# A change to a kernel

A Trainium2 kernel in raw Bass. Each change is traced through the code before it is run; then its result is given, and at the end why.

## The inputs

The reference program's inputs, by name, type and shape:

~~~text
x: float32 [2, 1024, 256]
ctx_1024: float32 [2, 154, 256]
L0_xattn_ln1_g: float32 [256]
L0_xattn_ln1_b: float32 [256]
L0_xattn_sa_wq: float32 [256, 256]
L0_xattn_sa_bq: float32 [256]
L0_xattn_sa_wk: float32 [256, 256]
L0_xattn_sa_bk: float32 [256]
L0_xattn_sa_wv: float32 [256, 256]
L0_xattn_sa_bv: float32 [256]
L0_xattn_sa_wo: float32 [256, 256]
L0_xattn_sa_bo: float32 [256]
L0_xattn_ln2_g: float32 [256]
L0_xattn_ln2_b: float32 [256]
L0_xattn_ca_wq: float32 [256, 256]
L0_xattn_ca_bq: float32 [256]
L0_xattn_ca_wk: float32 [256, 256]
L0_xattn_ca_bk: float32 [256]
L0_xattn_ca_wv: float32 [256, 256]
L0_xattn_ca_bv: float32 [256]
L0_xattn_ca_wo: float32 [256, 256]
L0_xattn_ca_bo: float32 [256]
L0_xattn_ln3_g: float32 [256]
L0_xattn_ln3_b: float32 [256]
L0_xattn_fc1_w: float32 [256, 1024]
L0_xattn_fc1_b: float32 [1024]
L0_xattn_fc2_w: float32 [1024, 256]
L0_xattn_fc2_b: float32 [256]
L1_xattn_Wq: float32 [256, 256]
L1_xattn_bq: float32 [256]
L1_xattn_Wk: float32 [256, 256]
L1_xattn_bk: float32 [256]
L1_xattn_Wv: float32 [256, 256]
L1_xattn_bv: float32 [256]
L1_xattn_W1: float32 [1024, 256]
L1_xattn_b1: float32 [1024]
L1_xattn_W2: float32 [256, 1024]
L1_xattn_b2: float32 [256]
L1_xattn_ln_g: float32 [256]
L1_xattn_ln_b: float32 [256]
~~~

## The kernel

This version passes the check below. Parts that the changes do not touch are left out, as marked.

~~~python
from contextlib import ExitStack
import numpy as np
import concourse.bass as bass
from concourse import mybir
F32 = mybir.dt.float32
BF16 = mybir.dt.bfloat16
I32 = mybir.dt.int32
ALU = mybir.AluOpType
ACT = mybir.ActivationFunctionType
AX = mybir.AxisListType
P = 128
B, LX, LY, E, H, FF = 2, 1024, 154, 256, 16, 1024
HD = E // H
CH = 512
NCHUNK = B * LX // CH
NT = CH // P
HG = 4
NHG = H // HG
KT = E // P
NM = FF // P
HH = H // KT
LYB = LY - P
LYP = 160
NPROD = 6
SROW = NPROD * HD
QPART = (0, 0, 1, 0, 1, 2)
KPART = (0, 1, 0, 2, 1, 0)
NEG = -1.0e30
EPS = 1e-5
SCALE = HD ** -0.5
RSQRT_GUESS = 0x5F3759DF
BIAS_ROWS = ("sa_bv", "sa_bo", "ca_bv", "ca_bo", "fc2_b", "l1_bv", "l1_b2")
COLS = {}
# ... lines 34 to 37 left out
NCOLS = sum(n for _, n in COLS.values())
NROW = 4
MASKW = 2 * P + P + 2 * P
def units(att, c):
    out = []
    if att == "sa":
        half = c % 2
        for t in range(NT):
            n = (t + 1) * P
            per = {1: 4, 2: 2, 3: 1, 4: 1}[t + 1]
            for h in range(0, HG, per):
                out.append([(t, h + i, half, n, 0, i * n) for i in range(per)])
            if half:
                for h in range(HG):
                    out.append([(t, h, 0, CH, 1, 0)])
    else:
        pairs = [(t, h) for h in range(HG) for t in range(NT)]
        for i in range(0, len(pairs), 3):
            out.append([(t, h, 0, LY, 0, LYP * j) for j, (t, h) in enumerate(pairs[i:i + 3])])
    return out
def groups(att, c):
    return list(range(NT * (c % 2 + 1))) if att == "sa" else ["A", "B"]
class Order(list):
    def __init__(self):
        super().__init__()
        self.waiting = None
        self.finishing = []
    def flush_fin(self):
        for it in self.finishing:
            self.append(("turn", *it))
        self.finishing = []
    def flush_pv(self):
        if self.waiting:
            att, c, hg, g = self.waiting
            self.append(("pv", att, c, hg, g))
            self.waiting = None
            if g == groups(att, c)[-1]:
                self.append(("evac", att, c, hg))
                self.finishing.append((att, c, hg))
                return
        self.flush_fin()
    def group(self, att, c, hg, g):
        self.append(("exp", att, c, hg, g))
        self.flush_pv()
        self.waiting = (att, c, hg, g)
    def drain(self):
        self.flush_pv()
        self.flush_fin()
def maxes(att, c, hg):
    return [("max", att, c, hg, u) for u in range(len(units(att, c)))] + [("row", att, c, hg)]
def cross(att, c):
    out = []
    for f in range(KT):
        out.append(("proj", "q" + att, c, f))
        hgs = (2 * f, 2 * f + 1)
        for hg in hgs:
            out += maxes(att, c, hg)
        for hg in hgs:
            out.append(("item", att, c, hg))
    out.append(("drain",))
    return out
def post(c):
    out = [("tr", "oT_sa", c, f) for f in range(KT)]
    out += [("wo", "sa", c, g) for g in range(NT // 2)]
    out += [("stats", "ln2", c)] + [("tr", "ln2", c, f) for f in range(KT)]
    out += cross("ca", c)
    out += [("tr", "oT_ca", c, f) for f in range(KT)]
    out += [("wo", "ca", c, g) for g in range(NT // 2)]
    out += [("stats", "ln3", c)] + [("tr", "ln3", c, f) for f in range(KT)]
    out += mlp(0, c)
    out += [("tr", "x3", c, f) for f in range(KT)]
    out += cross("la", c)
    out += [("addatt", c), ("stats", "ln4", c)] + [("tr", "ln4", c, f) for f in range(KT)]
    out += [("lnout", c)]
    out += mlp(1, c)
    out += [("store", c)]
    return out
def mlp(l, c):
    out = [("up", l, c, 0)]
    for m in range(1, NM):
        out += [("up", l, c, m), ("down", l, c, m - 1)]
    out += [("down", l, c, NM - 1)]
    out += [("res", l, c, g) for g in range(NT // 2)]
    return out
def prologue(c):
    out = [("load", c), ("stats", "ln1", c)] + [("tr", "ln1", c, f) for f in range(KT)]
    out += [("proj", "ks", c, f) for f in range(KT)]
    out += [("v", c, g) for g in range(NT // 2)]
    return out
def self_q(c):
    return [("proj", "qs", c, f) for f in range(KT)]
def order():
    o = Order()
    def emit(steps):
        for s in steps:
            if s[0] == "item":
                for g in groups(s[1], s[2]):
                    o.group(*s[1:], g)
            elif s[0] == "drain":
                o.drain()
            else:
                o.append(s)
    emit([("ctxk", l, f) for l in range(2) for f in range(KT)])
    emit([("ctxv", l, b) for l in range(2) for b in range(B)])
    for c in range(NCHUNK):
        emit(prologue(c) + self_q(c))
        emit(maxes("sa", c, 0))
        for hg in range(NHG):
            if hg + 1 < NHG:
                emit(maxes("sa", c, hg + 1))
            emit([("item", "sa", c, hg)])
        emit([("drain",)])
        emit(post(c))
    return list(o)
def build(nc, x, ctxT, sq, fcw, cols, rows, lnrow, ident, masks, trig, out):
    ORDER = order()
    nth, seen = {}, {}
    for s in ORDER:
        seen[s[0]] = seen.get(s[0], 0) + 1
        assert s not in nth, s
        nth[s] = seen[s[0]]
    chain_use, misc_use = {}, {}
    for s in ORDER:
        if s[0] in ("ctxk", "ctxv", "tr", "proj", "v", "wo"):
            chain_use[s] = len(chain_use)
# ... lines 163 to 167 left out
    with ExitStack() as ctx:
        def sb(name, shape, dt=F32):
            return ctx.enter_context(nc.sbuf_tensor(name, shape, dt))
        def psum(name):
            return ctx.enter_context(nc.psum_tensor(name, [P, 512], F32))
        def sem(name):
            return ctx.enter_context(nc.semaphore(name))
# ... lines 175 to 180 left out
        idb = sb("idb", [P, P], BF16)
        mask = sb("mask", [P, MASKW], BF16)
        maskw, maskt, maskb = mask[:, 0:2 * P], mask[:, 2 * P:3 * P], mask[:, 3 * P:5 * P]
# ... lines 184 to 187 left out
        KA = sb("KA", [SROW + 2, 2, H, CH], BF16)
        QA = sb("QA", [SROW + 2, H, CH], BF16)
        QC = sb("QC", [SROW + 2, HH, CH], BF16)
        KC = sb("KC", [SROW + 2, 2, H, B, LYP], BF16)
        V = sb("V", [P, 2, NT, H, HD + 1])
        VA = sb("VA", [P, 2, B, H, HD + 1])
        VB = sb("VB", [P, 2, B, NHG, HD + 1])
        probs = sb("probs", [P, 2, HG, CH])
# ... lines 196 to 214 left out
        NB = len(BIAS_ROWS) * E
# ... lines 216 to 219 left out
        ps_exp = [psum(f"ps_exp{i}") for i in range(2)]
# ... lines 221 to 235 left out
        s_exp_ready, s_exp_done = sem("exp_ready"), sem("exp_done")
# ... lines 237 to 239 left out
        s_p1, s_p3 = sem("part1_ready"), sem("parts_ready")
        s_put = {k: [sem(f"placed_{k}{f}") for f in range(KT)] for k in ("qs", "ks", "qc", "kc")}
# ... lines 242 to 246 left out
        def c0(name, i=0):
            return col[:, COLS[name][0] + i:COLS[name][0] + i + 1]
        def after_chain(eng, s):
            eng.wait_ge(s_chain_free[chain_use[s] % 2], chain_use[s] // 2 + 1)
        def after_misc(eng, s):
            eng.wait_ge(s_misc_free, misc_use[s] + 1)
        def operand(s):
            if s[0] == "ctxk":
                return "kc", s[2]
            return (s[1] if s[1] in ("qs", "ks") else "qc"), s[3]
        proj_nth, put_nth, item_nth, both_nth, grp_end, put_count, n_exps = {}, {}, {}, {}, {}, {}, 0
        for s in ORDER:
            if s[0] in ("proj", "ctxk"):
                proj_nth[s] = len(proj_nth) + 1
                put_count[operand(s)] = put_count.get(operand(s), 0) + 1
                put_nth[s] = put_count[operand(s)]
            elif s[0] == "row":
                item_nth[s[1:]] = len(item_nth) + 1
                if s[1] == "sa" and s[2] % 2:
                    both_nth[s[1:]] = len(both_nth) + 1
            elif s[0] == "exp":
                n_exps += 1 if s[4] == "B" else HG
                grp_end[s[1:]] = n_exps
        projs = sorted(proj_nth, key=proj_nth.get)
        def placed(eng, s):
            key, f = operand(s)
            eng.wait_ge(s_put[key][f], 16 * NPROD * (B if key == "kc" else 1) * put_nth[s])
        @block.sync
        def _(sp):
            sp.dma_start(idf[:, :], ident).then_inc(s_const, 16)
            sp.dma_start(cosT[:, :], trig[0]).then_inc(s_const, 16)
            sp.dma_start(sinT[:, :], trig[1]).then_inc(s_const, 16)
            sp.dma_start(col[:, :], cols).then_inc(s_cols, 16)
            sp.dma_start(cT, ctxT).then_inc(s_wctx, 16)
            for i, n in enumerate(("ca_wk", "ca_wv", "l1_wk", "l1_wv")):
                sp.dma_start(w_ctx[:, i], sq[n]).then_inc(s_wctx, 16)
            sp.dma_start(maskf, masks).then_inc(s_mask_in, 16)
            sp.dma_start(brow, rows).then_inc(s_rows_in, 16)
            for n in ("sa_wk", "sa_wv", "sa_wq"):
                sp.dma_start(w_sq[n][:, :, :], sq[n]).then_inc(s_wqkv, 16)
            def load(c):
                src = x[c // 2, (c % 2) * CH:(c % 2 + 1) * CH, :].rearrange("(t p) e -> p t e", p=P)
                sp.dma_start(xb[:, c % 2, :, :], src).then_inc(s_x[c % 2], 16)
            load(0)
            for n in ("sa_wo", "ca_wq", "ca_wo", "l1_wq"):
                sp.dma_start(w_sq[n][:, :, :], sq[n]).then_inc(s_wrest, 16)
            for l in range(2):
                sp.dma_start(w_up[l][:, :, :], fcw[2 * l]).then_inc(s_wrest, 16)
                sp.dma_start(w_down[l][:, :, :], fcw[2 * l + 1]).then_inc(s_wrest, 16)
            sp.dma_start(g4b4[:, :, :], lnrow).then_inc(s_wrest, 16)
            sp.wait_ge(s_bpart, 3)
            for i in range(3):
                sp.dma_start(bias3[i:i + 1, :, :], bpart[i]).then_inc(s_bmove, 16)
            for s in ORDER:
                k = s[0]
                if k == "load" and s[1] > 0:
                    c = s[1]
                    if c >= 2:
                        sp.wait_ge(s_stored[c % 2], 16 * (c // 2))
                    load(c)
                elif k in ("proj", "ctxk"):
                    i = proj_nth[s] % 2
                    sp.wait_ge(s_p3, proj_nth[s])
                    if k == "ctxk":
                        _, l, f = s
                        for g in range(NPROD):
                            for b in range(B):
                                sp.dma_start(KC[g * HD:(g + 1) * HD, l, f * HH:(f + 1) * HH, b, 0:LY],
                                             part[:, i, KPART[g], b * LY:(b + 1) * LY]).then_inc(s_put["kc"][f], 16)
                    else:
                        _, kind, c, f = s
                        key = operand(s)[0]
                        dst = {"qs": QA[:, f * HH:(f + 1) * HH, :], "ks": KA[:, c % 2, f * HH:(f + 1) * HH, :],
                               "qc": QC[:, :, :]}[key]
                        which = KPART if kind == "ks" else QPART
                        for g in range(NPROD):
                            sp.dma_start(dst[g * HD:(g + 1) * HD, :, :],
                                         part[:, i, which[g], :]).then_inc(s_put[key][f], 16)
                elif k == "row":
                    _, att, c, hg = s
                    n = item_nth[s[1:]]
                    after_misc(sp, s)
                    q, h0 = (QA, hg * HG) if att == "sa" else (QC, (hg % 2) * HG)
                    for i in range(2):
                        sp.dma_start(q[SROW + i:SROW + i + 1, h0:h0 + HG, :],
                                     mrow[:, n % NROW, i, :]).then_inc(s_mput[n % NROW], 16)
                elif k == "store":
                    c = s[1]
                    for g in range(NT // 2):
                        after_chain(sp, ("res", 1, c, g))
                    dst = out[c // 2, (c % 2) * CH:(c % 2 + 1) * CH, :].rearrange("(t p) e -> p t e", p=P)
                    sp.dma_start(dst, xb[:, c % 2, :, :]).then_inc(s_stored[c % 2], 16)
            for i in range(2):
                sp.wait_ge(s_stored[i], 16 * (NCHUNK // 2))
        @block.tensor
        def _(pe):
            pe.wait_ge(s_const, 48)
            pe.wait_ge(s_wctx, 80)
            n_max = [0]
            n_exp = [0]
            def chain_bank(s):
                n = chain_use[s]
                if n >= 2:
                    pe.wait_ge(s_chain_free[n % 2], n // 2)
                return ps_chain[n % 2]
            def misc_bank(s):
                n = misc_use[s]
                if n >= 1:
                    pe.wait_ge(s_misc_free, n)
                return ps_misc
            def add_bias(dst, name, m=P, start=True):
                i = BIAS_ROWS.index(name)
                pe.matmul(dst, ones3[0:3, 0:m], bias3[0:3, i, :], start=start, stop=False, skip_group_check=True)
            waited = set()
            def once(key, s, v):
                if key not in waited:
                    waited.add(key)
                    pe.wait_ge(s, v)
            for s in ORDER:
                k = s[0]
                if k == "ctxk":
                    _, l, f = s
                    bank = chain_bank(s)
                    for t in range(KT):
                        mm = pe.matmul(bank[:, 0:B * LY], w_ctx[:, 2 * l, t, f * P:(f + 1) * P], cT[:, t, :],
                                       start=(t == 0), stop=(t == KT - 1))
                    mm.then_inc(s_chain_ready, 1)
                elif k == "ctxv":
                    _, l, b = s
# ... lines 376 to 383 left out
                    for j in range(HG):
                        dst = bank[32 * j:32 * j + LYB, E:2 * E]
                        add_bias(dst, name, LYB, start=False)
                        for t in range(KT):
                            mm = pe.matmul(dst, cT[:, t, b * LY + P:(b + 1) * LY], w_ctx[:, 2 * l + 1, t, :],
                                           start=False, stop=(t == KT - 1), skip_group_check=True)
                    mm.then_inc(s_chain_ready, 1)
                elif k == "tr":
                    _, what, c, f = s
                    if what in ("ln1", "ln2", "ln3", "ln4"):
                        pe.wait_ge(s_xn, nth[("stats", what, c)])
                        src = xn
                    elif what == "x3":
# ... lines 397 to 404 left out
                    for t in range(NT):
                        mm = pe.transpose(bank[:, t * P:(t + 1) * P], src[:, t, f * P:(f + 1) * P], idf[:, :])
                    mm.then_inc(s_chain_ready, 1)
                elif k in ("proj", "v", "wo"):
                    what = "ln1" if k == "v" or (k == "proj" and s[1] in ("qs", "ks")) else None
# ... lines 410 to 431 left out
                    else:
                        for i in range(2):
# ... lines 434 to 436 left out
                            for t in range(KT):
                                mm = pe.matmul(dst, src[:, t, tok:tok + P], w[:, t, :],
                                               start=False, stop=(t == KT - 1), skip_group_check=True)
                    mm.then_inc(s_chain_ready, 1)
                elif k == "up":
                    _, l, c, m = s
                    after_chain(pe, ("tr", ("ln3", "ln4")[l], c, KT - 1))
                    bank = misc_bank(s)
                    for t in range(KT):
                        mm = pe.matmul(bank[:, :], w_up[l][:, t, m * P:(m + 1) * P], hT[:, 1, t, :],
                                       start=(t == 0), stop=(t == KT - 1))
                    mm.then_inc(s_misc_ready, 1)
                elif k == "down":
                    _, l, c, m = s
# ... lines 451 to 455 left out
                    for t in range(NT):
# ... lines 457 to 461 left out
                        if m == NM - 1 and t % 2:
                            mm.then_inc(s_chain_ready, 1)
                        elif t == NT - 1:
                            mm.then_inc(s_down, 1)
                elif k == "max":
                    _, att, c, hg, u = s
# ... lines 468 to 482 left out
                    for t, h, half, n, pt, at0 in unit:
# ... lines 484 to 496 left out
                        for a0, w0, mk in causal:
                            mm = pe.matmul(bank[:, at0 + a0:at0 + a0 + w0], idb[:, :], mk, start=False, stop=True)
                    mm.then_inc(s_max_ready, 1)
                elif k == "row":
                    n = item_nth[s[1:]]
                    _, att, c, hg = s
                    if s[1:] in both_nth:
                        pe.wait_ge(s_both, both_nth[s[1:]])
                    else:
                        pe.wait_ge(s_max_done, nth[("max", att, c, hg, len(units(att, c)) - 1)])
                    bank = misc_bank(s)
                    src = mcol[:, n % NROW, 0, :, :].rearrange("p h t -> p (h t)")
                    pe.transpose(bank[0:NT * HG, 0:P], src, idf[:, :]).then_inc(s_misc_ready, 1)
                elif k == "exp":
                    _, att, c, hg, g = s
                    if g == groups(att, c)[0]:
                        n = item_nth[(att, c, hg)]
                        pe.wait_ge(s_mput[n % NROW], 32 * ((n - 1) // NROW + 1))
                    l = int(att == "la")
                    for h in range(HG):
                        hh = hg * HG + h
                        if g == "B" and h:
                            pass
                        else:
                            if n_exp[0] >= 2:
                                pe.wait_ge(s_exp_done, n_exp[0] - 1)
                            bank = ps_exp[n_exp[0] % 2]
                            n_exp[0] += 1
                        if att == "sa":
                            r = g - NT * (c % 2)
                            q0 = max(r, 0) * P
                            mm = pe.matmul(bank[:, q0:CH], KA[:, g // NT, hh, (g % NT) * P:(g % NT + 1) * P],
                                           QA[:, hh, q0:CH], start=True, stop=(r < 0))
                            if r >= 0:
                                mm = pe.matmul(bank[:, q0:q0 + P], idb[:, :], maskt, start=False, stop=True)
                            mm.then_inc(s_exp_ready, 1)
                        elif g == "A":
                            causal = l and c % 2 == 0
                            q = QC[:, (hg % 2) * HG + h, :]
                            mm = pe.matmul(bank[:, :], KC[:, l, hh, c // 2, 0:P], q, start=True, stop=not causal)
                            if causal:
                                mm = pe.matmul(bank[:, 0:P], idb[:, :], maskt, start=False, stop=True)
                            mm.then_inc(s_exp_ready, 1)
                        else:
                            causal = l and c % 2 == 0
                            q = QC[:, (hg % 2) * HG + h, :]
                            mm = pe.matmul(bank[32 * h:32 * h + 32, :], KC[:, l, hh, c // 2, P:LYP], q,
                                           start=True, stop=not causal, skip_group_check=True)
                            if h == HG - 1:
                                if causal:
                                    mm = pe.matmul(bank[:, 0:2 * P], idb[:, :], maskb, start=False, stop=True,
                                                   skip_group_check=True)
                                mm.then_inc(s_exp_ready, 1)
                elif k == "pv":
                    _, att, c, hg, g = s
                    n = nth[s]
                    pe.wait_ge(s_exp_done, grp_end[(att, c, hg, g)])
                    first = g == groups(att, c)[0]
                    last = g == groups(att, c)[-1]
                    if first:
                        item = nth[("evac", att, c, hg)]
                        if item > 1:
                            pe.wait_ge(s_evac, item - 1)
                        if att == "sa":
                            for i in range(NT // 2):
                                after_chain(pe, ("v", c, i))
                    for h in range(HG):
# ... lines 564 to 573 left out
                        mm = pe.matmul(ps_o[p0:p0 + HD + 1, q0:CH], v, pr, start=first, stop=last,
                                       skip_group_check=True)
                    mm.then_inc(s_pv, 1)
                elif k == "turn":
                    n = nth[s]
                    pe.wait_ge(s_evac, n)
                    bank = misc_bank(s)
                    for t in range(NT):
                        mm = pe.transpose(bank[:, t * P:(t + 1) * P], osb[:, n % 2, t * P:(t + 1) * P], idf[:, :])
                    mm.then_inc(s_misc_ready, 1)
        @block.vector
        def _(dve):
            chain = [0]
            def link(ins):
                chain[0] += 1
                ins.then_inc(s_dve, 1)
                dve.wait_ge(s_dve, chain[0])
            dve.memset(ps_o[:, :], 0.0)
            dve.memset(KA[SROW:SROW + 2, :, :, :], 1.0).then_inc(s_ones, 1)
            dve.memset(KC[:, :, :, :, LY:LYP], 0.0).then_inc(s_ones, 1)
            dve.memset(KC[SROW:SROW + 2, :, :, :, 0:LY], 1.0).then_inc(s_ones, 1)
            dve.memset(ones3[:, :], 1.0).then_inc(s_ones, 1)
            dve.memset(V[:, :, :, :, HD:HD + 1], 1.0).then_inc(s_ones, 1)
# ... lines 597 to 600 left out
            dve.wait_ge(s_const, 48)
            dve.tensor_copy(idb[:, :], idf[:, :]).then_inc(s_mask, 1)
            dve.wait_ge(s_rows_in, 16)
            for i in range(3):
# ... lines 605 to 610 left out
            for s in ORDER:
# ... lines 612 to 647 left out
                elif k == "wo" or k == "res":
# ... lines 649 to 654 left out
                    xs = xb[:, c % 2, 2 * g:2 * g + 2, :].rearrange("p t e -> p (t e)")
                    dve.tensor_tensor(xs, xs, ps_chain[u % 2][:, :], ALU.add).then_inc(s_chain_free[u % 2], 1)
                elif k == "stats":
                    _, what, c = s
# ... lines 659 to 679 left out
                    if nth[s] > 1:
                        prev = stats[nth[s] - 2]
                        dve.wait_ge(s_chain_ready, chain_use[("tr", *prev[1:], KT - 1)] + 1)
                        if prev[1] == "ln4":
                            dve.wait_ge(s_lnout, prev[2] + 1)
# ... lines 685 to 688 left out
                elif k == "max":
                    _, att, c, hg, u = s
                    unit = units(att, c)[u]
                    n = item_nth[(att, c, hg)]
                    dve.wait_ge(s_max_ready, nth[s])
                    bank = ps_max[(nth[s] - 1) % 2]
                    t, h, _, w, pt, _ = unit[0]
# ... lines 696 to 699 left out
                    else:
                        k0 = h * NT + t
                        dst = mcol[:, n % NROW, 0, :, :].rearrange("p h t -> p (h t)")[:, k0:k0 + len(unit)]
                    dve.tensor_reduce(dst, src, AX.X, ALU.max).then_inc(s_max_done, 1)
                elif k == "row":
                    _, att, c, hg = s
                    n = item_nth[s[1:]]
                    if s[1:] in both_nth:
                        dve.wait_ge(s_max_done, nth[("max", att, c, hg, len(units(att, c)) - 1)])
                        m0, m1 = mcol[:, n % NROW, 0, :, :], mcol[:, n % NROW, 1, :, :]
                        dve.tensor_tensor(m0, m0, m1, ALU.max).then_inc(s_both, 1)
                    dve.wait_ge(s_misc_ready, misc_use[s] + 1)
                    src = ps_misc[0:NT * HG, 0:P]
# ... lines 713 to 715 left out
                elif k == "turn":
# ... lines 717 to 723 left out
                    link(dve.reciprocal(r, src[:, :, :, HD]))
                    dst = (a_sa if att == "sa" else a_ctx)[:, :, hg * HG * HD:(hg + 1) * HG * HD]
                    dst = dst.rearrange("p t (h d) -> p t h d", h=HG)
                    rb = r.unsqueeze(3).to_broadcast([P, NT, HG, HD])
                    dve.tensor_tensor(dst, src[:, :, :, 0:HD], rb, ALU.mult).then_inc(s_misc_free, 1)
        @block.scalar
        def _(act):
            act.wait_ge(s_cols, 16)
            n_exp = 0
            for s in ORDER:
                k = s[0]
                if k in ("tr", "v", "ctxv"):
                    u = chain_use[s]
                    act.wait_ge(s_chain_ready, u + 1)
                    bank = ps_chain[u % 2]
                if k == "tr":
                    _, what, c, f = s
                    dst = hT[:, 0 if what == "ln1" else 1, f, :]
                    if what[:2] == "ln":
                        ins = act.activation(dst, bank[:, :], ACT.Identity, bias=c0(what + "_b", f), scale=c0(what + "_g", f))
                    else:
                        ins = act.activation(dst, bank[:, :], ACT.Copy)
                    ins.then_inc(s_chain_free[u % 2], 1)
                elif k == "v":
                    _, c, g = s
                    act.activation(V[:, c % 2, 2 * g:2 * g + 2, :, 0:HD],
                                   bank[:, :].rearrange("p (t h d) -> p t h d", t=2, h=H),
                                   ACT.Copy).then_inc(s_chain_free[u % 2], 1)
                elif k == "ctxv":
                    _, l, b = s
                    act.activation(VA[:, l, b, :, 0:HD], bank[:, 0:E].rearrange("p (h d) -> p h d", h=H), ACT.Copy)
                    for j in range(HG):
                        q = slice(32 * j, 32 * j + LYB)
                        src = bank[q, E:2 * E].rearrange("p (g h d) -> p g h d", g=NHG, h=HG)[:, :, j, :]
                        ins = act.activation(VB[q, l, b, :, 0:HD], src, ACT.Copy)
                    ins.then_inc(s_chain_free[u % 2], 1)
                elif k == "up":
                    _, l, c, m = s
                    act.wait_ge(s_misc_ready, misc_use[s] + 1)
                    act.activation(hid[:, m % 2, :], ps_misc[:, :], (ACT.Gelu_apprx_tanh, ACT.Gelu)[l],
                                   bias=c0(("fc1_b", "l1_b1")[l], m)).then_inc(s_misc_free, 1)
                elif k == "exp":
                    _, att, c, hg, g = s
                    n = nth[s]
                    if n > 2:
                        act.wait_ge(s_pv, n - 2)
                    for h in range(1 if g == "B" else HG):
                        n_exp += 1
                        q0 = max(g - NT * (c % 2), 0) * P if att == "sa" else 0
                        act.wait_ge(s_exp_ready, n_exp)
                        act.activation(probs[:, n % 2, h, q0:CH], ps_exp[(n_exp - 1) % 2][:, q0:CH],
                                       ACT.Exp).then_inc(s_exp_done, 1)
                elif k == "evac":
                    _, att, c, hg = s
                    act.wait_ge(s_pv, nth[("pv", att, c, hg, groups(att, c)[-1])])
                    act.activation(osb[:, nth[s] % 2, :], ps_o[:, :], ACT.Copy).then_inc(s_evac, 1)
        @block.gpsimd
        def _(pool):
            pool.wait_ge(s_cols, 16)
            for name in ("sa_bq", "ca_bq", "l1_bq"):
                b = col[:, COLS[name][0]:COLS[name][0] + KT]
                pool.tensor_scalar(b, b, SCALE, None, ALU.mult).then_inc(s_scaled, 1)
            def scale(name):
                w = w_sq[name][:, :, :]
                pool.tensor_scalar(w, w, SCALE, None, ALU.mult).then_inc(s_scaled, 1)
            pool.wait_ge(s_wqkv, 48)
            scale("sa_wq")
            chain = 0
            for s in ORDER:
                k = s[0]
                if s == ("v", 0, 0):
                    pool.wait_ge(s_wrest, 16 * 9)
                    scale("ca_wq")
                    scale("l1_wq")
                if k in ("proj", "ctxk"):
                    n = proj_nth[s]
                    width = B * LY if k == "ctxk" else CH
                    r, w = rot[:, n % 2, 0:width], rest[:, n % 2, 0:width]
                    p1, p2, p3 = (part[:, n % 2, i, 0:width] for i in range(3))
                    pool.wait_ge(s_p1, n)
                    chain += 1
                    pool.tensor_tensor(w, r, p1, ALU.subtract).then_inc(s_pool, 1)
                    pool.wait_ge(s_pool, chain)
                    chain += 1
                    pool.tensor_copy(p2, w).then_inc(s_pool, 1)
                    pool.wait_ge(s_pool, chain)
                    pool.tensor_tensor(p3, w, p2, ALU.subtract).then_inc(s_p3, 1)
                elif k == "addatt":
                    c = s[1]
                    after_misc(pool, ("turn", "la", c, NHG - 1))
                    xs = xb[:, c % 2, :, :]
                    pool.tensor_tensor(xs, xs, a_ctx[:, :, :], ALU.add).then_inc(s_add, 1)
                elif k == "lnout":
                    c = s[1]
                    pool.wait_ge(s_xn, nth[("stats", "ln4", c)])
                    pool.wait_ge(s_wrest, 16 * 9)
                    for t in range(NT):
                        chain += 1
                        pool.tensor_tensor(xb[:, c % 2, t, :], xn[:, t, :], g4b4[:, 0, :], ALU.mult).then_inc(s_pool, 1)
                    pool.wait_ge(s_pool, chain)
                    for t in range(NT):
                        ins = pool.tensor_tensor(xb[:, c % 2, t, :], xb[:, c % 2, t, :], g4b4[:, 1, :], ALU.add)
                    ins.then_inc(s_lnout, 1)
def rows_first(a):
    return np.ascontiguousarray(a.reshape(-1, P, a.shape[1]).transpose(1, 0, 2))
def by_head(a):
    return a.reshape(a.shape[:-1] + (KT, HH, HD)).swapaxes(-1, -2).reshape(a.shape)
def constants():
    q, k = np.arange(P)[:, None], np.arange(2 * P)[None, :]
    first = np.where(k > q, NEG, 0.0)
    second = np.where(q > k[:, :P], NEG, 0.0)
    last = np.where(P + q % 32 > k, NEG, 0.0)
    masks = np.concatenate([first, second, last], 1).astype(np.float32)
    inv = (1.0 / np.float32(10000.0) ** (np.arange(0, HD, 2, dtype=np.float32) / np.float32(HD))).astype(np.float32)
    angle = np.outer(np.arange(LX, dtype=np.float32), inv).astype(np.float32)
    row = np.arange(P) // HH
    cos = np.cos(angle).T[row % (HD // 2)]
    sin = np.sin(angle).T[row % (HD // 2)] * np.where(row < HD // 2, 1.0, -1.0)[:, None]
    return np.eye(P, dtype=np.float32), masks, np.stack([cos, sin]).astype(np.float32)
def kernel(**inputs):
# ... lines 844 to 850 left out
    heads = ("sa_bq", "sa_bk", "ca_bq", "ca_bk", "l1_bq", "l1_bk")
# ... lines 852 to 869 left out
    t = {k: nc.dram_tensor("in_" + k, v.shape, F32, kind="ExternalInput").ap() for k, v in data.items()}
    out = nc.dram_tensor("out", (B, LX, E), F32, kind="ExternalOutput").ap()
# ... lines 872 to 876 left out
~~~

## The check

Each version is built for the chip and then run in the instruction-level simulator with its race detector on. The run must end, and the outputs must be finite and agree with the reference within bounds. A version can fail by a data race, a semaphore race, a deadlock, NaN or inf, wrong values, a read of memory that it has not written, or a refusal by the build. The simulator fills memory that was never written with NaN and refuses most reads of bytes that still belong to an earlier tile.

## Change 1, to the kernel above

~~~diff
--- before.py
+++ after.py
@@ -57,98 +57,145 @@
     return out
 def groups(att, c):
     return list(range(NT * (c % 2 + 1))) if att == "sa" else ["A", "B"]
-class Order(list):
-    def __init__(self):
-        super().__init__()
-        self.waiting = None
-        self.finishing = []
-    def flush_fin(self):
-        for it in self.finishing:
-            self.append(("turn", *it))
-        self.finishing = []
-    def flush_pv(self):
-        if self.waiting:
-            att, c, hg, g = self.waiting
-            self.append(("pv", att, c, hg, g))
-            self.waiting = None
-            if g == groups(att, c)[-1]:
-                self.append(("evac", att, c, hg))
-                self.finishing.append((att, c, hg))
-                return
-        self.flush_fin()
-    def group(self, att, c, hg, g):
-        self.append(("exp", att, c, hg, g))
-        self.flush_pv()
-        self.waiting = (att, c, hg, g)
-    def drain(self):
-        self.flush_pv()
-        self.flush_fin()
+def heads(g):
+    return range(1 if g == "B" else HG)
 def maxes(att, c, hg):
     return [("max", att, c, hg, u) for u in range(len(units(att, c)))] + [("row", att, c, hg)]
+def exps(att, c, hg):
+    return [("exp", att, c, hg, g, h) for g in groups(att, c) for h in heads(g)]
+def weave(main, filler):
+    out, done = [], 0
+    for i, s in enumerate(main):
+        out.append(s)
+        while done * len(main) < (i + 1) * len(filler):
+            out.append(filler[done])
+            done += 1
+    return out
+def attend(att, c, hgs):
+    out = maxes(att, c, hgs[0])
+    for i, hg in enumerate(hgs):
+        out += weave(exps(att, c, hg), maxes(att, c, hgs[i + 1]) if i + 1 < len(hgs) else [])
+    return out
 def cross(att, c):
-    out = []
+    out = [("proj", "q" + att, c, 0), ("place", "q" + att, c, 0), ("proj", "q" + att, c, 1)]
     for f in range(KT):
-        out.append(("proj", "q" + att, c, f))
-        hgs = (2 * f, 2 * f + 1)
-        for hg in hgs:
-            out += maxes(att, c, hg)
-        for hg in hgs:
-            out.append(("item", att, c, hg))
-    out.append(("drain",))
-    return out
-def post(c):
-    out = [("tr", "oT_sa", c, f) for f in range(KT)]
-    out += [("wo", "sa", c, g) for g in range(NT // 2)]
-    out += [("stats", "ln2", c)] + [("tr", "ln2", c, f) for f in range(KT)]
-    out += cross("ca", c)
-    out += [("tr", "oT_ca", c, f) for f in range(KT)]
-    out += [("wo", "ca", c, g) for g in range(NT // 2)]
-    out += [("stats", "ln3", c)] + [("tr", "ln3", c, f) for f in range(KT)]
-    out += mlp(0, c)
-    out += [("tr", "x3", c, f) for f in range(KT)]
-    out += cross("la", c)
-    out += [("addatt", c), ("stats", "ln4", c)] + [("tr", "ln4", c, f) for f in range(KT)]
-    out += [("lnout", c)]
-    out += mlp(1, c)
-    out += [("store", c)]
-    return out
+        out += [("place", "q" + att, c, f)] * f + attend(att, c, (2 * f, 2 * f + 1))
+    return out + [("drain", att, c)]
+def norm(name, c):
+    return [("stats", name, c)] + [("tr", name, c, f) for f in range(KT)]
 def mlp(l, c):
     out = [("up", l, c, 0)]
     for m in range(1, NM):
         out += [("up", l, c, m), ("down", l, c, m - 1)]
-    out += [("down", l, c, NM - 1)]
-    out += [("res", l, c, g) for g in range(NT // 2)]
+    return out + [("down", l, c, NM - 1)] + [("res", l, c, g) for g in range(NT // 2)]
+def output(att, c):
+    return [("tr", "oT_" + att, c, f) for f in range(KT)] + [("wo", att, c, g) for g in range(NT // 2)]
+def post(c):
+    return ([("need", "sa", c)] + output("sa", c) + norm("ln2", c) + cross("ca", c) + output("ca", c)
+            + norm("ln3", c) + mlp(0, c) + [("tr", "x3", c, f) for f in range(KT)] + cross("la", c)
+            + [("addatt", c)] + norm("ln4", c) + [("lnout", c)] + mlp(1, c) + [("store", c)])
+def prologue(c):
+    out = [("need", "sa", c - 1)] if c and c % 2 == 0 else []
+    out += [("load", c)] + norm("ln1", c)
+    for f in range(KT):
+        out += [("proj", "ks", c, f), ("place", "ks", c, f)]
+    return out + [("v", c, g) for g in range(NT // 2)] + [("done", "pro", c)]
+def self_attention(c):
+    out = [("need", "pro", c)]
+    for f in range(KT):
+        out += [("proj", "qs", c, f), ("place", "qs", c, f)]
+    return out + attend("sa", c, range(NHG)) + [("drain", "sa", c)]
+COST = {"tr": 0.3, "proj": 1.7, "v": 2.0, "wo": 2.0, "up": 1.7, "down": 1.8, "max": 0.25, "row": 0.1,
+        "exp": 0.5, "ctxk": 1.1, "ctxv": 2.0}
+DELAY = {"stats": 5.0, "tr": 0.8, "place": 6.0, "row": 4.0, "res": 1.0, "wo": 1.0, "addatt": 3.0,
+         "drain": 3.5, "load": 3.0}
+def order():
+    threads = [[s for c in range(NCHUNK) for s in prologue(c)],
+               [s for c in range(NCHUNK) for s in post(c)],
+               [s for c in range(NCHUNK) for s in self_attention(c)]]
+    out, at, ready, now, done = [], [0, 0, 0], [0.0] * 3, 0.0, set()
+    item, norming, hidden = None, None, None
+    waiting, turning = [], []
+    emitted, projected, rowed = set(), [], []
+    def due(s):
+        if s[0] == "load":
+            return s[1] < 2 or ("store", s[1] - 2) in emitted
+        if s[0] == "proj":
+            return len(projected) < 2 or ("place", *projected[-2][1:]) in emitted
+        if s[0] == "row":
+            return len(rowed) < NROW or ("exp", *rowed[-NROW][1:], groups(*rowed[-NROW][1:3])[0], 0) in emitted
+        if s[0] == "exp" and s[1] == "sa" and s[2] > 0:
+            return ("tr", "oT_sa", s[2] - 1, KT - 1) in emitted
+        if s[:2] == ("tr", "ln1") and s[2] > 0:
+            return ("proj", "qs", s[2] - 1, KT - 1) in emitted
+        return True
+    def flush():
+        turns = list(turning)
+        turning.clear()
+        if waiting:
+            att, c, hg, g = waiting.pop()
+            out.append(("pv", att, c, hg, g))
+            if g == groups(att, c)[-1]:
+                out.append(("evac", att, c, hg))
+                turning.append(("turn", att, c, hg))
+        out.extend(turns)
+    out += [("ctxk", l, f) for l in range(2) for f in range(KT)]
+    out += [("ctxv", l, b) for l in range(2) for b in range(B)]
+    while any(at[i] < len(threads[i]) for i in range(3)):
+        best = None
+        for i in range(3):
+            if at[i] == len(threads[i]):
+                continue
+            s = threads[i][at[i]]
+            if s[0] == "need" and s[1:] not in done:
+                continue
+            if hidden not in (None, i):
+                continue
+            if s[0] == "stats" and norming is not None:
+                continue
+            if s[0] == "exp" and item not in (None, i):
+                continue
+            if not due(s):
+                continue
+            if item == i and s[0] != "exp" and s[0] not in ("max", "row"):
+                continue
+            if best is None or (ready[i] <= now < ready[best]) or (ready[i] < ready[best] and ready[best] > now):
+                best = i
+        i, s = best, threads[best][at[best]]
+        emitted.add(s)
+        if s[0] == "proj":
+            projected.append(s)
+        elif s[0] == "row":
+            rowed.append(s)
+        at[i] += 1
+        k = s[0]
+        now = max(now, ready[i]) + COST.get(k, 0)
+        ready[i] = now + DELAY.get(k, 0)
+        if k == "exp":
+            item = i
+            out.append(s)
+            if s[5] == heads(s[4])[-1]:
+                flush()
+                waiting.append(s[1:5])
+                if s[4] == groups(s[1], s[2])[-1]:
+                    item = None
+        elif k == "drain":
+            flush()
+            flush()
+            done.add(s[1:])
+        elif k == "done":
+            done.add(s[1:])
+        elif k != "need":
+            out.append(s)
+        if k == "stats":
+            norming = i
+        elif k == "lnout" or (k == "tr" and s[1] in ("ln1", "ln2", "ln3") and s[3] == KT - 1):
+            norming = None
+        if k == "up":
+            hidden = i
+        elif k == "res" and s[3] == NT // 2 - 1:
+            hidden = None
     return out
-def prologue(c):
-    out = [("load", c), ("stats", "ln1", c)] + [("tr", "ln1", c, f) for f in range(KT)]
-    out += [("proj", "ks", c, f) for f in range(KT)]
-    out += [("v", c, g) for g in range(NT // 2)]
-    return out
-def self_q(c):
-    return [("proj", "qs", c, f) for f in range(KT)]
-def order():
-    o = Order()
-    def emit(steps):
-        for s in steps:
-            if s[0] == "item":
-                for g in groups(s[1], s[2]):
-                    o.group(*s[1:], g)
-            elif s[0] == "drain":
-                o.drain()
-            else:
-                o.append(s)
-    emit([("ctxk", l, f) for l in range(2) for f in range(KT)])
-    emit([("ctxv", l, b) for l in range(2) for b in range(B)])
-    for c in range(NCHUNK):
-        emit(prologue(c) + self_q(c))
-        emit(maxes("sa", c, 0))
-        for hg in range(NHG):
-            if hg + 1 < NHG:
-                emit(maxes("sa", c, hg + 1))
-            emit([("item", "sa", c, hg)])
-        emit([("drain",)])
-        emit(post(c))
-    return list(o)
 def build(nc, x, ctxT, sq, fcw, cols, rows, lnrow, ident, masks, trig, out):
     ORDER = order()
     nth, seen = {}, {}
@@ -254,7 +301,7 @@
             if s[0] == "ctxk":
                 return "kc", s[2]
             return (s[1] if s[1] in ("qs", "ks") else "qc"), s[3]
-        proj_nth, put_nth, item_nth, both_nth, grp_end, put_count, n_exps = {}, {}, {}, {}, {}, {}, 0
+        proj_nth, put_nth, item_nth, both_nth, exp_nth, put_count = {}, {}, {}, {}, {}, {}
         for s in ORDER:
             if s[0] in ("proj", "ctxk"):
                 proj_nth[s] = len(proj_nth) + 1
@@ -265,8 +312,18 @@
                 if s[1] == "sa" and s[2] % 2:
                     both_nth[s[1:]] = len(both_nth) + 1
             elif s[0] == "exp":
-                n_exps += 1 if s[4] == "B" else HG
-                grp_end[s[1:]] = n_exps
+                exp_nth[s] = len(exp_nth) + 1
+        last_exp, latest = {}, {}
+        for s in ORDER:
+            if s[0] == "exp":
+                _, att, c, hg, g, h = s
+                latest["qs" if att == "sa" else "qc", hg // 2 if att == "sa" else 0] = exp_nth[s]
+                if att == "sa":
+                    latest["ks", hg // 2, g // NT] = exp_nth[s]
+            elif s[0] == "place":
+                _, kind, c, f = s
+                key = {"qs": ("qs", f), "ks": ("ks", f, c % 2)}.get(kind, ("qc", 0))
+                last_exp[s] = latest.get(key)
         projs = sorted(proj_nth, key=proj_nth.get)
         def placed(eng, s):
             key, f = operand(s)
@@ -304,9 +361,10 @@
                     if c >= 2:
                         sp.wait_ge(s_stored[c % 2], 16 * (c // 2))
                     load(c)
-                elif k in ("proj", "ctxk"):
-                    i = proj_nth[s] % 2
-                    sp.wait_ge(s_p3, proj_nth[s])
+                elif k in ("place", "ctxk"):
+                    p = s if k == "ctxk" else ("proj", *s[1:])
+                    i = proj_nth[p] % 2
+                    sp.wait_ge(s_p3, proj_nth[p])
                     if k == "ctxk":
                         _, l, f = s
                         for g in range(NPROD):
@@ -315,7 +373,10 @@
                                              part[:, i, KPART[g], b * LY:(b + 1) * LY]).then_inc(s_put["kc"][f], 16)
                     else:
                         _, kind, c, f = s
-                        key = operand(s)[0]
+                        key = operand(p)[0]
+                        before = last_exp[s]
+                        if before is not None:
+                            sp.wait_ge(s_exp_done, before)
                         dst = {"qs": QA[:, f * HH:(f + 1) * HH, :], "ks": KA[:, c % 2, f * HH:(f + 1) * HH, :],
                                "qc": QC[:, :, :]}[key]
                         which = KPART if kind == "ks" else QPART
@@ -343,7 +404,6 @@
             pe.wait_ge(s_const, 48)
             pe.wait_ge(s_wctx, 80)
             n_max = [0]
-            n_exp = [0]
             def chain_bank(s):
                 n = chain_use[s]
                 if n >= 2:
@@ -508,49 +568,42 @@
                     src = mcol[:, n % NROW, 0, :, :].rearrange("p h t -> p (h t)")
                     pe.transpose(bank[0:NT * HG, 0:P], src, idf[:, :]).then_inc(s_misc_ready, 1)
                 elif k == "exp":
-                    _, att, c, hg, g = s
-                    if g == groups(att, c)[0]:
+                    _, att, c, hg, g, h = s
+                    if g == groups(att, c)[0] and h == 0:
                         n = item_nth[(att, c, hg)]
                         pe.wait_ge(s_mput[n % NROW], 32 * ((n - 1) // NROW + 1))
+                    n = exp_nth[s]
+                    if n > 2:
+                        pe.wait_ge(s_exp_done, n - 2)
+                    bank = ps_exp[n % 2]
                     l = int(att == "la")
-                    for h in range(HG):
-                        hh = hg * HG + h
-                        if g == "B" and h:
-                            pass
-                        else:
-                            if n_exp[0] >= 2:
-                                pe.wait_ge(s_exp_done, n_exp[0] - 1)
-                            bank = ps_exp[n_exp[0] % 2]
-                            n_exp[0] += 1
-                        if att == "sa":
-                            r = g - NT * (c % 2)
-                            q0 = max(r, 0) * P
-                            mm = pe.matmul(bank[:, q0:CH], KA[:, g // NT, hh, (g % NT) * P:(g % NT + 1) * P],
-                                           QA[:, hh, q0:CH], start=True, stop=(r < 0))
-                            if r >= 0:
-                                mm = pe.matmul(bank[:, q0:q0 + P], idb[:, :], maskt, start=False, stop=True)
-                            mm.then_inc(s_exp_ready, 1)
-                        elif g == "A":
-                            causal = l and c % 2 == 0
-                            q = QC[:, (hg % 2) * HG + h, :]
-                            mm = pe.matmul(bank[:, :], KC[:, l, hh, c // 2, 0:P], q, start=True, stop=not causal)
-                            if causal:
-                                mm = pe.matmul(bank[:, 0:P], idb[:, :], maskt, start=False, stop=True)
-                            mm.then_inc(s_exp_ready, 1)
-                        else:
-                            causal = l and c % 2 == 0
-                            q = QC[:, (hg % 2) * HG + h, :]
-                            mm = pe.matmul(bank[32 * h:32 * h + 32, :], KC[:, l, hh, c // 2, P:LYP], q,
-                                           start=True, stop=not causal, skip_group_check=True)
-                            if h == HG - 1:
-                                if causal:
-                                    mm = pe.matmul(bank[:, 0:2 * P], idb[:, :], maskb, start=False, stop=True,
-                                                   skip_group_check=True)
-                                mm.then_inc(s_exp_ready, 1)
+                    hh = hg * HG + h
+                    causal = l and c % 2 == 0
+                    if att == "sa":
+                        r = g - NT * (c % 2)
+                        q0 = max(r, 0) * P
+                        mm = pe.matmul(bank[:, q0:CH], KA[:, g // NT, hh, (g % NT) * P:(g % NT + 1) * P],
+                                       QA[:, hh, q0:CH], start=True, stop=(r < 0))
+                        if r >= 0:
+                            mm = pe.matmul(bank[:, q0:q0 + P], idb[:, :], maskt, start=False, stop=True)
+                    elif g == "A":
+                        mm = pe.matmul(bank[:, :], KC[:, l, hh, c // 2, 0:P], QC[:, (hg % 2) * HG + h, :],
+                                       start=True, stop=not causal)
+                        if causal:
+                            mm = pe.matmul(bank[:, 0:P], idb[:, :], maskt, start=False, stop=True)
+                    else:
+                        for h in range(HG):
+                            mm = pe.matmul(bank[32 * h:32 * h + 32, :], KC[:, l, hg * HG + h, c // 2, P:LYP],
+                                           QC[:, (hg % 2) * HG + h, :], start=True, stop=not causal,
+                                           skip_group_check=True)
+                        if causal:
+                            mm = pe.matmul(bank[:, 0:2 * P], idb[:, :], maskb, start=False, stop=True,
+                                           skip_group_check=True)
+                    mm.then_inc(s_exp_ready, 1)
                 elif k == "pv":
                     _, att, c, hg, g = s
                     n = nth[s]
-                    pe.wait_ge(s_exp_done, grp_end[(att, c, hg, g)])
+                    pe.wait_ge(s_exp_done, exp_nth[("exp", att, c, hg, g, heads(g)[-1])])
                     first = g == groups(att, c)[0]
                     last = g == groups(att, c)[-1]
                     if first:
@@ -729,7 +782,6 @@
         @block.scalar
         def _(act):
             act.wait_ge(s_cols, 16)
-            n_exp = 0
             for s in ORDER:
                 k = s[0]
                 if k in ("tr", "v", "ctxv"):
@@ -763,16 +815,14 @@
                     act.activation(hid[:, m % 2, :], ps_misc[:, :], (ACT.Gelu_apprx_tanh, ACT.Gelu)[l],
                                    bias=c0(("fc1_b", "l1_b1")[l], m)).then_inc(s_misc_free, 1)
                 elif k == "exp":
-                    _, att, c, hg, g = s
-                    n = nth[s]
-                    if n > 2:
+                    _, att, c, hg, g, h = s
+                    n = nth[("pv", att, c, hg, g)]
+                    if n > 2 and h == 0:
                         act.wait_ge(s_pv, n - 2)
-                    for h in range(1 if g == "B" else HG):
-                        n_exp += 1
-                        q0 = max(g - NT * (c % 2), 0) * P if att == "sa" else 0
-                        act.wait_ge(s_exp_ready, n_exp)
-                        act.activation(probs[:, n % 2, h, q0:CH], ps_exp[(n_exp - 1) % 2][:, q0:CH],
-                                       ACT.Exp).then_inc(s_exp_done, 1)
+                    act.wait_ge(s_exp_ready, exp_nth[s])
+                    q0 = max(g - NT * (c % 2), 0) * P if att == "sa" else 0
+                    act.activation(probs[:, n % 2, h, q0:CH], ps_exp[exp_nth[s] % 2][:, q0:CH],
+                                   ACT.Exp).then_inc(s_exp_done, 1)
                 elif k == "evac":
                     _, att, c, hg = s
                     act.wait_ge(s_pv, nth[("pv", att, c, hg, groups(att, c)[-1])])
~~~

### Trace

1. Hunks in order.
   - `Order` goes. `heads`, `exps`, `weave`, `attend` and a scheduler over three threads (prologue, post, self attention) fix ORDER. "exp" becomes one step per head. "place" is a new step for SP.
   - `exp_nth` replaces `grp_end`; `last_exp` is new.
   - SP: DMAs into QA, KA and QC move from "proj" to "place", with a wait on `s_exp_done`.
   - PE and ACT: ps_exp indexing becomes `exp_nth % 2`; probs slots come from the pv number; the pv wait is renumbered.

2. ps_exp. PE waits `s_exp_done >= n - 2` for n > 2 and writes `ps_exp[n % 2]`. Trip 1 uses bank 1, trip 2 bank 0, trip 3 waits for 1 and reuses bank 1. ACT waits `s_exp_ready >= n` and reads the same bank. Group B counts once on both sides, since `heads("B")` is range(1) while its inner loop issues four matmuls and one increment. The counts agree.

3. probs. ACT takes n from `nth[("pv", ...)]` and waits `s_pv >= n - 2` at h == 0. Is pv order equal to group order? `item` keeps one thread's exps together through an item, and `flush` empties `waiting` before the next group is appended. When group n starts, pv n-2 is already in ORDER, so this wait points backwards. A drain during another thread's partial group only emits completed groups.

4. ps_o and osb. A new item's first pv waits `s_evac >= item - 1`, and evac is emitted straight after the last pv. Turn n-2 precedes item n's last pv on PE. Matmuls complete in program order by the Trainium skill's tensor engine page, so evac n, which waits on `s_pv`, cannot overwrite an osb half still being read.

5. QA overwritten by `place qs c f`. Readers are the max and exp matmuls of chunk c-1, head groups 2f and 2f+1. `latest["qs", hg // 2]` is the last such exp. Each head group's maxes precede its exps on PE, so `s_exp_done >= before` covers both. For QC, place f=1 comes after `attend(0,1)` and waits for the last exp of group 1; place f=0 of the next attention waits for group 3. Closed by `sp.wait_ge(s_exp_done, before)`.

6. KA. ks of chunk 1 fills half 1, which chunk 0 never reads. ks of chunk 2 fills half 0 after `("need", "sa", 1)`, with the key `("ks", f, 0)` giving chunk 1's last reader. ks of chunk 3 fills half 1, last read by chunk 1. Covered.

7. V. v of chunk 2 is emitted after chunk 1's drain, so the pv matmuls precede it on PE and ACT writes V only after `s_chain_ready`. That orders the writes.

8. part, two slots. Post emits proj f=1 long before its place. Could a third proj reuse its slot? `due` demands that `projected[-2]` be placed. Say qca f1 is proj n; another thread may issue n+1 and place it, but n+2 is withheld. DVE's own slot wait is in left-out lines. Places out of proj order still wait `s_p3 >= proj_nth[p]`, a monotone count. Within one (key, f) the order is kept by a single thread, so `placed` values remain right.

9. Rows SROW of QA and QC. SP writes them after `after_misc`. The row transpose follows its maxes on PE, which follow the former item's exps on those heads. In order completion closes this.

10. s_mput and the row slots. The wait is `32 * ((n - 1) // NROW + 1)` on slot n % 4. Row n+4 is withheld until exp h=0 of n is emitted, so PE has passed the wait before the later row's transpose. No mixed increments.

11. mcol[n % 4] is the sharper question: item n is numbered by its row, yet its maxes run earlier and another thread's rows may come between. Trouble needs four intervening rows. During sa's woven maxes, sa holds `item`, so post can add one row and then needs an exp. During sa's first maxes, post can add rows 0 and 1, then `place` gives 6.0 of delay and `row` gives 4.0; chunk 1 needs 11 + 4 maxes, 15 * 0.25 = 3.75. Four rows do not fit.

12. Can the scheduler run dry (best None)? A row inside a held item is not due if `rowed[-4]` belongs to the other thread, whose exp is barred by `item`. Say post's row is outstanding: after its 4.0 delay, post has the lower index and takes the item at the next gap, before sa emits four rows. Say sa's row is outstanding: post emits rows 0, 1, 2 with its 6.0 and 4.0 delays, in which sa takes its exp. Would `("tr", "oT_sa", c-1)` bar that exp? Prologue c needs `("store", c - 2)`, so post is already on chunk c-1, where oT_sa comes first. No stuck point is found, though the full order is not enumerated.

13. hT, xn, chain banks. hT half 0: tr ln1 of c waits for proj qs c-1 f=1 to be emitted, the last reader but v, and v precedes it in prologue c-1. Of the three threads, hT half 1 belongs to post alone. xn: `norming` holds from stats to the last tr, or to lnout for ln4, matching DVE's waits on `prev`. The mlp holds both chain banks and hid; `hidden` bars the other threads until the second res.

14. a_sa: turns of chunk c follow tr oT_sa of c-1 by the exp condition, and each turn's PE work follows that tr. a_ctx: only post writes it; the following stats ln4 has left-out waits on the add. xb: load c has `s_stored`, with the store earlier in ORDER.

15. Cross-engine cycle? SP's place waits on exps earlier in ORDER, PE's exps on rows earlier in ORDER, ACT on earlier PE steps. Every printed wait points backwards on all queues.

16. Names. `heads` is a module function; the `heads` tuple is local to `kernel`, and `build` is at module level. "place" is unique per (kind, c, f): `[...] * f` gives zero for f = 0 and one for f = 1. `grp_end` and `n_exp` have no printed user left. Operands are unchanged in shape and dtype.

17. Weighing: no fault is established. The riskiest new access is the QA/QC overwrite by the detached place, closed by `sp.wait_ge(s_exp_done, before)`; the remaining risk lies in the heuristic order meeting left-out DVE and PE waits. The forecast is a pass.

Verdict before the run: it passes the check (chance of passing: 77 in 100).

### Result

The version passed the check.

## Why change 1 passed

A near version deadlocked:

~~~text
DeadlockException: Deadlock detected!
simulate(): machine quiescent with 31 timeline(s) still parked — deadlock:
  core 0 I-10687: parked on SemWait { wait: SyncWait { sync_type: semaphore, id: 132, ant_name: Some("part1_ready"), wait_mode: sem_ge_imm, wait_value: Some(16), wait_reg: None }, receive_overhead_ns: 35 }
  core 0 I-243: parked on SemWait { wait: SyncWait { sync_type: semaphore, id: 109, ant_name: Some("stored0"), wait_mode: sem_ge_imm, wait_value: Some(16), wait_reg: None }, receive_overhead_ns: 0 }
[cut]
~~~

From that version to this one:

~~~diff
--- before.py
+++ after.py
@@ -78,7 +78,7 @@
     return out
 def cross(att, c):
-    out = [("proj", "q" + att, c, f) for f in range(KT)]
+    out = [("proj", "q" + att, c, 0), ("place", "q" + att, c, 0), ("proj", "q" + att, c, 1)]
     for f in range(KT):
-        out += [("place", "q" + att, c, f)] + attend(att, c, (2 * f, 2 * f + 1))
+        out += [("place", "q" + att, c, f)] * f + attend(att, c, (2 * f, 2 * f + 1))
     return out + [("drain", att, c)]
 def norm(name, c):
@@ -117,4 +117,17 @@
     item, norming, hidden = None, None, None
     waiting, turning = [], []
+    emitted, projected, rowed = set(), [], []
+    def due(s):
+        if s[0] == "load":
+            return s[1] < 2 or ("store", s[1] - 2) in emitted
+        if s[0] == "proj":
+            return len(projected) < 2 or ("place", *projected[-2][1:]) in emitted
+        if s[0] == "row":
+            return len(rowed) < NROW or ("exp", *rowed[-NROW][1:], groups(*rowed[-NROW][1:3])[0], 0) in emitted
+        if s[0] == "exp" and s[1] == "sa" and s[2] > 0:
+            return ("tr", "oT_sa", s[2] - 1, KT - 1) in emitted
+        if s[:2] == ("tr", "ln1") and s[2] > 0:
+            return ("proj", "qs", s[2] - 1, KT - 1) in emitted
+        return True
     def flush():
         turns = list(turning)
@@ -143,4 +156,6 @@
             if s[0] == "exp" and item not in (None, i):
                 continue
+            if not due(s):
+                continue
             if item == i and s[0] != "exp" and s[0] not in ("max", "row"):
                 continue
@@ -148,4 +163,9 @@
                 best = i
         i, s = best, threads[best][at[best]]
+        emitted.add(s)
+        if s[0] == "proj":
+            projected.append(s)
+        elif s[0] == "row":
+            rowed.append(s)
         at[i] += 1
         k = s[0]
~~~

The easiest break is a wait that points forward on the waiting engine's own queue. SP executes ORDER in sequence. At `load` of chunk 2 it runs `sp.wait_ge(s_stored[c % 2], 16 * (c // 2))`, that is `stored0` at 16. Only the DMA of `("store", 0)`, also issued by SP, supplies that increment. Prologue and post are now separate threads, and `("need", "sa", 1)` says nothing about whether post 0 has ended. What keeps the store first is `return s[1] < 2 or ("store", s[1] - 2) in emitted`, consulted by `if not due(s):` and fed by `emitted.add(s)`.

The near version lacks these lines. Its message shows I-243 parked on `stored0` at 16. Among the printed waits only the load of chunk 2 has that value, since SP's closing waits ask for 32. SP then never reaches the store or later places. The second parked wait, `part1_ready` at 16, matches Pool's `pool.wait_ge(s_p1, n)` for the sixteenth step in `proj_nth`, which counts the four `ctxk` steps too. It likely starves behind SP.

The deciding rule comes from the code and the message: on an in-order queue, the instruction whose increment a wait needs must precede that wait. The old single-thread order put store 0 before load 2. The `due` clauses and the change to `cross` arrived together and were not run separately.

On a chip. No chip run of this version is shown, and a pass in the simulator leaves that open.

The trace in hindsight. The forecast was right. Steps 12 and 14 decided it: "Prologue c needs `("store", c - 2)`" and "the store earlier in ORDER". Neither followed SP blocking on its own later store, and step 17 named the QA/QC overwrite as riskiest.

Step 11 is false: "chunk 1 needs 11 + 4 maxes, 15 * 0.25 = 3.75". `if half:` stands inside the loop over t, so it is 11 + 16 = 27 maxes, costing 6.75. Four post rows still need three gaps of at least 4.0.

Steps 11 and 12 judged the schedule without enumerating it, and step 15 asserted its claim in general terms. The pass settles that the scheduler completes and the simulated run does not deadlock. Steps 8 and 14 touched left-out DVE waits.

To carry over. When one fixed instruction order is replaced by interleaved threads, check for each wait that the instruction raising its semaphore is emitted earlier, beginning with waits whose increment comes from the same in-order queue, such as SP's load waiting for SP's store.
